# A change to a kernel

A Trainium2 kernel in Tile for eight cores. Each change is traced through the code before it is run; then its result is given, and at the end why.

## The inputs

From the reference program:

~~~python
kernel_name = 'mk_metaformer_d2_conv_nchw2048_r4_70dbf0'
~~~

The reference program's inputs, by name, type and shape, before any split over the cores:

~~~text
x: bfloat16 [4, 512, 16, 16]
L0_conv_w1: bfloat16 [64, 512]
L0_conv_b1: bfloat16 [64]
L0_conv_w2: bfloat16 [64, 512]
L0_conv_b2: bfloat16 [64]
L0_conv_w3: bfloat16 [512, 512]
L0_conv_b3: bfloat16 [512]
L0_conv_alpha: bfloat16 [1]
L0_ffn_ln_weight: bfloat16 [512]
L0_ffn_router_weight: bfloat16 [512, 16]
L0_ffn_gate_up_proj: bfloat16 [16, 512, 2048]
L0_ffn_down_proj: bfloat16 [16, 1024, 512]
L0_ffn_shared_gate_w: bfloat16 [512, 1024]
L0_ffn_shared_up_w: bfloat16 [512, 1024]
L0_ffn_shared_down_w: bfloat16 [1024, 512]
L1_conv_W: bfloat16 [512, 512, 9, 1]
L1_conv_b: bfloat16 [512]
L1_ffn_w1: bfloat16 [1408, 512]
L1_ffn_w2: bfloat16 [1408, 512]
L1_ffn_w3: bfloat16 [512, 1408]
~~~

## The kernel

This version passes the check below. Lines that stand in the diff are not repeated here, as marked.

~~~python
import concourse.bass as bass
# ... lines 2 to 7 stand in the diff
GROUPS = [list(range(8))]
ALL = ("core_a", "core_b", "hbm")
CAP = 56
# ... lines 11 to 17 stand in the diff
        "x": (("core_a", "core_b"), None, None, None),
        "L1_conv_W": (ALL, None, None, None),
        "L1_ffn_w1": (ALL, None),
        "L1_ffn_w2": (ALL, None),
        "L1_ffn_w3": (ALL, None),
    }
def kernel(tc, ins, outs):
    nc = tc.nc
    from contextlib import ExitStack
# ... lines 27 to 39 stand in the diff
    A.dma_start(out=w12[0:64, :], in_=ins["L0_conv_w1"][:, :])
    A.dma_start(out=w12[64:128, :], in_=ins["L0_conv_w2"][:, :])
    w3n = cp.tile([128, 4, 512], BF, name="w3n")
    SP.dma_start(out=w3n[:], in_=ins["L0_conv_w3"][:, :].rearrange("(o p) c -> p o c", p=128))
    b12 = cp.tile([128, 128], BF, name="b12")
    SP.dma_start(out=b12[:, 0:64], in_=ins["L0_conv_b1"][:].partition_broadcast(128))
    SP.dma_start(out=b12[:, 64:128], in_=ins["L0_conv_b2"][:].partition_broadcast(128))
    b3 = cp.tile([128, 512], BF, name="b3")
    SP.dma_start(out=b3[:], in_=ins["L0_conv_b3"][:].partition_broadcast(128))
    alpha = cp.tile([128, 1], BF, name="alpha")
    SP.dma_start(out=alpha[:], in_=ins["L0_conv_alpha"][:].partition_broadcast(128))
    lnw = cp.tile([128, 4], BF, name="lnw")
    SP.dma_start(out=lnw[:], in_=ins["L0_ffn_ln_weight"][:].rearrange("(k p) -> p k", p=128))
    rw = cp.tile([128, 4, 16], BF, name="rw")
    SP.dma_start(out=rw[:], in_=ins["L0_ffn_router_weight"][:, :].rearrange("(k p) e -> p k e", p=128))
    spid = SP.partition_id()
    gu, dn = ins["L0_ffn_gate_up_proj"], ins["L0_ffn_down_proj"]
    wg, wd = [], []
    for e in range(2):
        wg.append(cp.tile([128, 4, 2048], BF, name=f"wg{e}"))
        wd.append(cp.tile([128, 8, 512], BF, name=f"wd{e}"))
    def load_gu(e):
        src = gu[bass.ds(spid * 2 + e, 1)].rearrange("o (k p) f -> p (o k) f", p=128)
        return [SP.dma_start(out=wg[e][:, 0:2, :], in_=src[:, 0:2, :]),
                SP.dma_start(out=wg[e][:, 2:4, :], in_=src[:, 2:4, :])]
    def load_dn(e):
        src = dn[bass.ds(spid * 2 + e, 1)].rearrange("o (k p) f -> p (o k) f", p=128)
        return SP.dma_start(out=wd[e][:], in_=src)
    load_gu(0)
    sg_w = cp.tile([128, 4, 1024], BF, name="sg_w")
    SP.dma_start(out=sg_w[:], in_=ins["L0_ffn_shared_gate_w"][:, :].rearrange("(k p) f -> p k f", p=128))
    su_w = cp.tile([128, 4, 1024], BF, name="su_w")
    SP.dma_start(out=su_w[:], in_=ins["L0_ffn_shared_up_w"][:, :].rearrange("(k p) f -> p k f", p=128))
    load_dn(0)
    brow = cp.tile([128, 512], BF, name="brow")
    P.memset(brow[:], 0.0)
    sd_w = cp.tile([128, 8, 512], BF, name="sd_w")
    wcv = cp.tile([64, 4608], BF, name="wcv")
    f1 = cp.tile([88, 2, 512], BF, name="f1")
    f2 = cp.tile([88, 2, 512], BF, name="f2")
    f3 = cp.tile([64, 1408], BF, name="f3")
    def late_loads(after):
        def ld(d):
            for one in after:
                tc.add_manual_dep(d.ins, one.ins.name, mybir.DependencyInfo(mybir.DependencyClass.Sync, mybir.DependencyReason.DATA), reason="load behind the dispatch")
        ld(SP.dma_start(out=f1[:], in_=ins["L1_ffn_w1"][:, :].rearrange("(a p) c -> p a c", p=88)))
        ld(SP.dma_start(out=f2[:], in_=ins["L1_ffn_w2"][:, :].rearrange("(a p) c -> p a c", p=88)))
        ld(SP.dma_start(out=f3[:], in_=ins["L1_ffn_w3"][:, :]))
        ld(SP.dma_start(out=wcv[:], in_=ins["L1_conv_W"].rearrange("o c k u -> o (c k u)")))
        ld(SP.dma_start(out=brow[0:1, :], in_=ins["L1_conv_b"][:].unsqueeze(0)))
        for d in load_gu(1):
            ld(d)
        ld(load_dn(1))
        ld(SP.dma_start(out=sd_w[:], in_=ins["L0_ffn_shared_down_w"][:, :].rearrange("(k p) f -> p k f", p=128)))
    ident = cp.tile([128, 128], BF, name="ident")
    P.memset(ident[:], 1.0)
    P.affine_select(out=ident[:], in_=ident[:], compare_op=ALU.is_equal, fill=0.0, base=0,
                    pattern=[[-1, 128]], channel_multiplier=1)
    negm = cp.tile([128, 128], BF, name="negm")
    V.memset(negm[:], -1.0 / 512)
    ones = cp.tile([128, 128], BF, name="ones")
    V.memset(ones[:], 1.0)
    tri = cp.tile([128, 128], BF, name="tri")
    P.memset(tri[:], 1.0)
    P.affine_select(out=tri[:], in_=tri[:], compare_op=ALU.is_ge, fill=0.0, base=0,
                    pattern=[[1, 128]], channel_multiplier=-1)
    iot = cp.tile([128, CAP], BF, name="iot")
# ... lines 107 to 121 stand in the diff
    for half in range(2):
        off = (vp % 2) * 8 if half == 0 else 8 - (vp % 2) * 8
        V.tensor_tensor(
            out=xcen[:, half].rearrange("p k (h w) -> p k h w", w=8),
            in0=xcv[:, :, :, bass.ds(off, 8)],
# ... lines 127 to 144 stand in the diff
    rr = cp.tile([128, 2], F32, name="rr")
    junk = cp.tile([128, 512], BF, name="junk")
    for half in range(2):
        p = pst(BF)
        for k in range(4):
            tr(p[:, k * 128:(k + 1) * 128], xcen[:, half, k, :])
        pT.append(p)
        A.activation(junk[:], p[:, 0:512], AF.Square, accum_out=ssq[:, half:half + 1])
        q = pst()
        lo = 64 * half
# ... lines 155 to 162 stand in the diff
    pA = pst()
    for k in range(4):
        T.matmul(pA[:], xcen[:, 0, k, :], w3T[:, k, :], start=k == 0, stop=k == 3)
    z = cp.tile([128, 192], BF, name="z")
    V.scalar_tensor_tensor(out=z[:, 0:128], in0=pE[0][:, 0:128], scalar=rr[:, 0:1], in1=b12[:], op0=ALU.mult, op1=ALU.add)
    V.scalar_tensor_tensor(out=z[:, 128:192], in0=pE[1][:, 64:128], scalar=rr[:, 1:2], in1=b12[:, 64:128], op0=ALU.mult, op1=ALU.add)
    pz = pst(BF)
    for i in range(3):
        tr(pz[0:64, i * 128:(i + 1) * 128], z[:, i * 64:(i + 1) * 64])
    eT = cp.tile([64, 384], BF, name="eT")
    V.tensor_scalar(out=eT[:], in0=pz[0:64, 0:384], scalar1=0.0, scalar2=None, op0=ALU.max)
    psc = pst()
    T.matmul(psc[:, 0:256], eT[:, 0:128], eT[:, 128:384], start=True, stop=True)
    nmx = cp.tile([128, 1], F32, name="nmx")
    V.tensor_reduce(out=nmx[:], in_=psc[:, 0:256], axis=AX.X, op=ALU.max, negate=True)
    U = cp.tile([128, 256], BF, name="U")
    usum = cp.tile([128, 1], F32, name="usum")
    A.activation(U[:], psc[:, 0:256], AF.Exp, bias=nmx[:], accum_out=usum[:])
    Vt = cp.tile([128, 2, 512], BF, name="Vt")
    for half in range(2):
        A.activation(Vt[:, half, :], pT[half][:, 0:512], AF.Copy, scale=rr[:, half:half + 1])
    xa = cp.tile([128, 512], F32, name="xa")
    V.scalar_tensor_tensor(out=xa[:], in0=pA[:], scalar=rr[:, 0:1], in1=b3[:], op0=ALU.mult, op1=ALU.add)
    xb = cp.tile([128, 512], F32, name="xb")
    V.scalar_tensor_tensor(out=xb[:], in0=xa[:], scalar=0.0, in1=pX[:, 0:512], op0=ALU.max, op1=ALU.add)
    pU = pst(BF)
    for i in range(2):
        tr(pU[:, i * 128:(i + 1) * 128], U[:, i * 128:(i + 1) * 128])
    UT = cp.tile([128, 256], BF, name="UT")
    V.tensor_copy(UT[:], pU[:, 0:256])
    coef = cp.tile([128, 1], F32, name="coef")
    V.reciprocal(coef[:], usum[:])
    V.tensor_tensor(out=coef[:], in0=coef[:], in1=alpha[:], op=ALU.mult)
    pO = pst()
    for i in range(2):
        T.matmul(pO[:], UT[:, i * 128:(i + 1) * 128], Vt[:, i, :], start=i == 0, stop=i == 1)
    x1 = cp.tile([128, 512], F32, name="x1")
    V.scalar_tensor_tensor(out=x1[:], in0=pO[:], scalar=coef[:], in1=xb[:], op0=ALU.mult, op1=ALU.add)
    def stats(src, mulv, addv, nm):
        st = cp.tile([128, 6], F32, name=f"st{nm}")
# ... lines 203 to 212 stand in the diff
    V.tensor_scalar(out=xh[:], in0=x1[:], scalar1=mv[:, 0:1], scalar2=rho[:], op0=ALU.subtract, op1=ALU.mult)
    ph = pst(BF)
    for k in range(4):
        tr(ph[:, k * 128:(k + 1) * 128], xh[:, k * 128:(k + 1) * 128])
    xnT = cp.tile([128, 4, 128], BF, name="xnT")
    V.tensor_tensor(out=xnT[:], in0=ph[:, 0:512].rearrange("p (k t) -> p k t", k=4),
                    in1=lnw[:].unsqueeze(2).to_broadcast([128, 4, 128]), op=ALU.mult)
# ... lines 220 to 225 stand in the diff
    V.tensor_scalar(out=mask[:], in0=pl[:, 0:16], scalar1=m8[:, 3:4], scalar2=None, op0=ALU.is_ge)
    pc = pst()
    T.matmul(pc[:, 0:16], tri[:], mask[:], start=True, stop=True)
    posm = cp.tile([128, 16], BF, name="posm")
    V.tensor_tensor(out=posm[:], in0=pc[:, 0:16], in1=mask[:], op=ALU.mult)
    Sm = cp.tile([128, 2, 8, CAP], BF, name="Sm")
# ... lines 232 to 237 stand in the diff
                        in1=posv[:, e, :].unsqueeze(2).to_broadcast([128, 8, CAP]), op=ALU.is_equal)
        s = cp.tile([128, 8, 4 * CAP], BF, name=f"xs{e}")
        for k in range(4):
            pg = pst()
            T.matmul(pg[:, 0:NS], xh[:, k * 128:(k + 1) * 128], Sm[:, e].rearrange("t d s -> t (d s)"), start=True, stop=True)
            dst = s[:, :, k * CAP:(k + 1) * CAP]
            src = pg[:, 0:NS].rearrange("p (d s) -> p d s", d=8)
            if k % 2:
                V.tensor_scalar(out=dst, in0=src, scalar1=lnwf[:, k:k + 1], scalar2=None, op0=ALU.mult)
            else:
                A.activation(dst, src, AF.Copy, scale=lnwf[:, k:k + 1])
        xs.append(s)
        xr.append(cp.tile([128, 8, 4 * CAP], BF, name=f"xr{e}"))
    with tc.collective(replica_groups=GROUPS, shared_outs=[xr[0][:], xr[1][:]], sems=2) as cc:
        incs = [cc.remote_dma_broadcast_einops(xr[e][:], xs[e][:], remote_sem=cc.sems[e], rearrange="R P S f -> S P R f")
                for e in range(2)]
        for e in range(2):
            cc.wait_inc(cc.sems[e], incs[e], acquire=[xr[e][:]])
        late_loads(cc.triggers)
    lg = cp.tile([128, 20], F32, name="lg")
    V.memset(lg[:, 16:20], BIG)
    V.tensor_copy(lg[:, 0:16], pl[:, 0:16])
    nm8 = cp.tile([128, 1], F32, name="nm8")
    V.tensor_scalar(out=nm8[:], in0=m8[:, 0:1], scalar1=-1.0, scalar2=None, op0=ALU.mult)
    tie = cp.tile([128, 2], F32, name="tie")
    V.tensor_reduce(out=tie[:, 0:1], in_=mask[:], axis=AX.X, op=ALU.add)
    V.tensor_reduce(out=tie[:, 1:2], in_=posm[:], axis=AX.X, op=ALU.max)
    V.tensor_scalar(out=tie[:, 0:1], in0=tie[:, 0:1], scalar1=4.5, scalar2=None, op0=ALU.is_gt)
    bad = cp.tile([128, 1], BF, name="bad")
    V.scalar_tensor_tensor(out=bad[:], in0=tie[:, 1:2], scalar=CAP + 0.5, in1=tie[:, 0:1], op0=ALU.is_gt, op1=ALU.max)
    pb = pst()
    T.matmul(pb[0:1, 0:1], bad[:], ones[:, 0:1], start=True, stop=True)
    flag = cp.tile([1, 1], mybir.dt.int32, name="flag")
    V.tensor_copy(flag[:], pb[0:1, 0:1])
    ex = cp.tile([128, 16], F32, name="ex")
    exs = cp.tile([128, 1], F32, name="exs")
    A.activation(ex[:], lg[:, 0:16], AF.Exp, bias=nm8[:], accum_out=exs[:])
    rs = cp.tile([128, 1], F32, name="rs")
    V.reciprocal(rs[:], exs[:])
    V.tensor_scalar(out=ex[:], in0=ex[:], scalar1=rs[:], scalar2=None, op0=ALU.mult)
    keep = cp.tile([128, 1], F32, name="keep")
    V.tensor_scalar(out=keep[:], in0=tie[:, 0:1], scalar1=-1.0, scalar2=1.0, op0=ALU.mult, op1=ALU.add)
# ... lines 280 to 310 stand in the diff
            i0 = cc.remote_dma_broadcast_einops(sumr[:], sums[:], remote_sem=cc.sems[0], repeat="R p f -> S p R f")
# ... lines 312 to 320 stand in the diff
        P.memset(onesf[:], 1.0)
        pq = pst()
        T.matmul(pq[:, 0:4], onesf[:], sumt[:], start=True, stop=True)
        wsc = cp.tile([128, 4], F32, name="wsc")
        V.tensor_scalar(out=wsc[:], in0=pq[:, 0:4], scalar1=1.0 / (1408 * 512), scalar2=1e-5, op0=ALU.mult, op1=ALU.max)
        wiv = cp.tile([128, 4], F32, name="wiv")
        V.reciprocal(wiv[:], wsc[:])
        wqs = [cp.tile([128, 704], BF, name=f"wqs{j}") for j in range(3)]
        for j, (src, n, m) in enumerate(((f1, 88, 1024), (f2, 88, 1024), (f3, 64, 1408))):
# ... lines 330 to 352 stand in the diff
            V.tensor_tensor(out=SA[:, e].rearrange("t m d p -> t d m p"), in0=Sm[:, e].rearrange("t d (m p) -> t d m p", m=4),
                            in1=affv[:, e, :].unsqueeze(2).unsqueeze(3).to_broadcast([128, 8, 4, PC]), op=ALU.mult)
        AT = cp.tile([MR, 8, 128], BF, name="AT", tag="Vt")
        pw = pst(BF)
        for e in range(2):
            for m in range(4):
                j = e * 4 + m
# ... lines 360 to 365 stand in the diff
        for i in range(8):
            pg, pu = pst(), pst()
            rhs = [xr[e][:, :, k * CAP:(k + 1) * CAP] for k in range(4)]
            for k in range(4):
                T.matmul(pg[:, 0:NS], wg[e][:, k, i * 128:(i + 1) * 128], rhs[k], start=k == 0, stop=k == 3)
            for k in range(4):
                T.matmul(pu[:, 0:NS], wg[e][:, k, 1024 + i * 128:1024 + (i + 1) * 128], rhs[k], start=k == 0, stop=k == 3)
            sl = wk.tile([128, NS], BF, name="slm", tag="sl")
            A.activation(sl[:], pg[:, 0:NS], AF.Silu)
# ... lines 375 to 380 stand in the diff
            for m in range(4):
                py = pst()
                for i in range(8):
                    T.matmul(py[0:MR, :], h[:, i, m * MR:(m + 1) * MR], wd[e][:, i, :], start=i == 0, stop=i == 7)
                if m % 2:
                    V.tensor_copy(ys[:, m, :], py[0:MR, :])
                    inc = cc.remote_dma_broadcast_einops(y[m // 2][:], ys[:, m - 1:m + 1, :], remote_sem=cc.sems[m // 2],
                                                         rearrange="R (S p) m f -> S (R p) m f")
                else:
                    A.copy(ys[:, m, :], py[0:MR, :])
# ... lines 391 to 433 stand in the diff
        for g in range(2):
            V.tensor_scalar(out=dst[:, 2 * g:2 * g + 2, :], in0=sl_(g, k), scalar1=0.0, scalar2=None, op0=ALU.max)
    def step(k, src):
        for kp, g in ((0, 0), (0, 1), (1, 0), (1, 1)):
            for kk in range(2):
                kb = 2 * kp + kk
                for ml in range(2):
# ... lines 441 to 485 stand in the diff
    for c in range(4):
        pg, pu = pst(), pst()
        for j, p in ((0, pg), (1, pu)):
            for k in range(4):
                o = k * 176
                T.matmul(p[:, 0:352], qT[:, k, :], wq[j][:, 2 * c:2 * c + 2, o:o + 176], start=k == 0, stop=k == 3)
        sl = wk.tile([128, 352], F32, name="slf", tag="sl")
# ... lines 493 to 544 stand in the diff
~~~

## The check

Each version is built for the chip and then run in the instruction-level simulator with its race detector on. The run must end, and the outputs must be finite and agree with the reference within bounds. A version can fail by a data race, a semaphore race, a deadlock, NaN or inf, wrong values, a read of memory that it has not written, or a refusal by the build. The simulator fills memory that was never written with NaN and refuses most reads of bytes that still belong to an earlier tile. Tile gives a tile its slot at its first write; tiles of one tag take their slots in the order in which the code first writes them, while other ready work may be reordered; a deadlock over slots is found when the kernel is built.

## Change 1, to the kernel above

~~~diff
--- before.py
+++ after.py
@@ -2,6 +2,7 @@
 from concourse import mybir
 F32 = mybir.dt.float32
 BF = mybir.dt.bfloat16
+F16 = mybir.dt.float16
 AF = mybir.ActivationFunctionType
 ALU = mybir.AluOpType
 AX = mybir.AxisListType
@@ -11,7 +12,7 @@
 PC = CAP // 4
 NS = 8 * CAP
 MR = 8 * PC
-MAGIC = 12582912.0
+OFF16 = 1536.0
 BIG = 3.0e38
 def input_shard_spec():
     return {
@@ -27,13 +28,16 @@
     with ExitStack() as stack:
         cp = stack.enter_context(tc.sbuf_pool(name="cp", bufs=1))
         wk = stack.enter_context(tc.sbuf_pool(name="wk", bufs=3))
-        ps = stack.enter_context(tc.psum_pool(name="ps", bufs=8))
-        _emit(tc, nc, ins, outs, cp, wk, ps)
-def _emit(tc, nc, ins, outs, cp, wk, ps):
+        ps = stack.enter_context(tc.psum_pool(name="ps", bufs=6))
+        hold = stack.enter_context(tc.psum_pool(name="hold", bufs=2))
+        _emit(tc, nc, ins, outs, cp, wk, ps, hold)
+def _emit(tc, nc, ins, outs, cp, wk, ps, hold):
     V, A, P, T, SP = nc.vector, nc.scalar, nc.gpsimd, nc.tensor, nc.sync
     def pst(dt=F32):
         n = 512 if dt is F32 else 1024
         return ps.tile([128, n], dt, name="ps", tag="ps")
+    def hst():
+        return hold.tile([128, 512], F32, name="hold", tag="hold")
     xc = cp.tile([128, 4, 256], BF, name="xc")
     SP.dma_start(out=xc[:], in_=ins["x"][0].rearrange("(k p) h w -> p k (h w)", p=128))
     w12 = cp.tile([128, 512], BF, name="w12")
@@ -107,15 +111,21 @@
     P.iota(iot[:], pattern=[[1, CAP]], base=1, channel_multiplier=0, allow_small_or_imprecise_dtypes=True)
     nhalf = cp.tile([128, 1], F32, name="nhalf")
     P.memset(nhalf[:], -0.5)
+    off16 = cp.tile([128, 1], F32, name="off16")
+    P.memset(off16[:], OFF16)
+    identh = cp.tile([128, 128], F16, name="identh")
+    P.tensor_copy(identh[:], ident[:])
     def rsqrt(dst, src):
         P.tensor_tensor(out=dst, in0=src, in1=nhalf[:], op=ALU.pow)
     def tr(out, in_):
         T.transpose(out, in_, ident[0:in_.shape[0], 0:in_.shape[0]])
+    def trh(out, in_):
+        T.transpose(out, in_, identh[:])
     pm = pst()
     for k in range(4):
         T.matmul(pm[:, 0:256], negm[:], xc[:, k, :], start=k == 0, stop=k == 3)
     vp = V.partition_id()
-    ap_ = A.partition_id()
+    pp = P.partition_id()
     xcv = xc[:].rearrange("p k (h w) -> p k h w", w=16)
     pmv = pm[:, 0:256].rearrange("p (h w) -> p h w", w=16)
     xcen = cp.tile([128, 2, 4, 128], BF, name="xcen")
@@ -127,18 +137,12 @@
             in1=pmv[:, :, bass.ds(off, 8)].unsqueeze(1).to_broadcast([128, 4, 16, 8]),
             op=ALU.add)
     xo = cp.tile([128, 4, 128], BF, name="xo")
-    A.copy(xo[:].rearrange("p k (h w) -> p k h w", w=8), xcv[:, :, :, bass.ds((ap_ % 2) * 8, 8)])
+    P.tensor_copy(xo[:].rearrange("p k (h w) -> p k h w", w=8), xcv[:, :, :, bass.ds((pp % 2) * 8, 8)])
     w12T = cp.tile([128, 4, 128], BF, name="w12T")
     pw = pst(BF)
     for k in range(4):
         tr(pw[:, k * 128:(k + 1) * 128], w12[:, k * 128:(k + 1) * 128])
     A.copy(w12T[:].rearrange("p k d -> p (k d)"), pw[:, 0:512])
-    w3T = cp.tile([128, 4, 512], BF, name="w3T")
-    for k in range(4):
-        pw = pst(BF)
-        for o in range(4):
-            tr(pw[:, o * 128:(o + 1) * 128], w3n[:, o, k * 128:(k + 1) * 128])
-        A.copy(w3T[:, k, :], pw[:, 0:512])
     pT = []
     pE = []
     ssq = cp.tile([128, 2], F32, name="ssq")
@@ -155,8 +159,14 @@
         for k in range(4):
             T.matmul(q[:, lo:128], xcen[:, half, k, :], w12T[:, k, lo:128], start=k == 0, stop=k == 3)
         pE.append(q)
-    V.tensor_scalar(out=rr[:], in0=ssq[:], scalar1=1.0 / 512, scalar2=1e-6, op0=ALU.mult, op1=ALU.add)
+    P.tensor_scalar(out=rr[:], in0=ssq[:], scalar1=1.0 / 512, scalar2=1e-6, op0=ALU.mult, op1=ALU.add)
     P.tensor_tensor(out=rr[:], in0=rr[:], in1=nhalf[:].to_broadcast([128, 2]), op=ALU.pow)
+    w3T = cp.tile([128, 4, 512], BF, name="w3T")
+    for k in range(4):
+        pw = pst(BF)
+        for o in range(4):
+            tr(pw[:, o * 128:(o + 1) * 128], w3n[:, o, k * 128:(k + 1) * 128])
+        A.copy(w3T[:, k, :], pw[:, 0:512])
     pX = pst(BF)
     for k in range(4):
         tr(pX[:, k * 128:(k + 1) * 128], xo[:, k, :])
@@ -203,10 +213,9 @@
         V.bn_stats(st[:], src)
         mv = cp.tile([128, 2], F32, name=f"mv{nm}")
         V.bn_aggr(mv[:], st[:])
-        rv = cp.tile([128, 1], F32, name=f"rv{nm}")
-        V.tensor_scalar(out=rv[:], in0=mv[:, 1:2], scalar1=mulv, scalar2=addv, op0=ALU.mult, op1=ALU.add)
         rh = cp.tile([128, 1], F32, name=f"rh{nm}")
-        rsqrt(rh[:], rv[:])
+        P.tensor_scalar(out=rh[:], in0=mv[:, 1:2], scalar1=mulv, scalar2=addv, op0=ALU.mult, op1=ALU.add)
+        rsqrt(rh[:], rh[:])
         return mv, rh
     mv, rho = stats(x1[:], 1.0 + 1e-6, 1e-11, "b")
     xh = cp.tile([128, 512], BF, name="xh")
@@ -220,6 +229,21 @@
     pl = pst()
     for k in range(4):
         T.matmul(pl[:, 0:16], xnT[:, k, :], rw[:, k, :], start=k == 0, stop=k == 3)
+    hsT = cp.tile([128, 8, 128], BF, name="hsT")
+    def shared_mm(i):
+        b = hst()[:].rearrange("p (j u t) -> p j u t", u=2, t=128)
+        first = True
+        for j in range(2):
+            for u, wt in ((0, sg_w), (1, su_w)):
+                for k in range(4):
+                    c = (2 * i + j) * 128
+                    T.matmul(b[:, j, u], wt[:, k, c:c + 128], xnT[:, k, :], start=first, stop=k == 3, skip_group_check=True)
+                    first = False
+        return b
+    def shared_evac(i, b):
+        sl = wk.tile([128, 2, 128], BF, name="sl", tag="sl")
+        A.activation(sl[:], b[:, :, 0], AF.Silu)
+        V.tensor_tensor(out=hsT[:, 2 * i:2 * i + 2, :], in0=b[:, :, 1], in1=sl[:], op=ALU.mult)
     m8 = cp.tile([128, 8], F32, name="m8")
     V.max(m8[:], pl[:, 0:16])
     mask = cp.tile([128, 16], BF, name="mask")
@@ -232,6 +256,7 @@
     posv = posm[:].rearrange("t (d e) -> t e d", e=2)
     lnwf = cp.tile([128, 4], F32, name="lnwf")
     V.tensor_copy(lnwf[:], lnw[:])
+    sh = [shared_mm(i) for i in range(2)]
     xs, xr = [], []
     for e in range(2):
         V.tensor_tensor(out=Sm[:, e], in0=iot[:].unsqueeze(1).to_broadcast([128, 8, CAP]),
@@ -280,31 +305,31 @@
     aff = cp.tile([128, 16], F32, name="aff")
     V.scalar_tensor_tensor(out=aff[:], in0=ex[:], scalar=keep[:], in1=mask[:], op0=ALU.mult, op1=ALU.mult)
     affv = aff[:].rearrange("t (d e) -> t e d", e=2)
-    hsT = cp.tile([128, 8, 128], BF, name="hsT")
-    for i in range(8):
-        pg, pu = pst(), pst()
-        for k in range(4):
-            T.matmul(pg[:, 0:128], sg_w[:, k, i * 128:(i + 1) * 128], xnT[:, k, :], start=k == 0, stop=k == 3)
-        for k in range(4):
-            T.matmul(pu[:, 0:128], su_w[:, k, i * 128:(i + 1) * 128], xnT[:, k, :], start=k == 0, stop=k == 3)
-        sl = wk.tile([128, 128], BF, name="sl", tag="sl")
-        A.activation(sl[:], pg[:, 0:128], AF.Silu)
-        V.tensor_tensor(out=hsT[:, i, :], in0=pu[:, 0:128], in1=sl[:], op=ALU.mult)
+    for i in range(2):
+        shared_evac(i, sh[i])
+    for i in range(2, 4):
+        shared_evac(i, shared_mm(i))
+    x1hl = cp.tile([128, 2, 512], BF, name="x1hl", tag="xcen")
+    P.tensor_copy(x1hl[:, 0], x1[:])
+    P.tensor_tensor(out=x1hl[:, 1], in0=x1[:], in1=x1hl[:, 0], op=ALU.subtract)
     W = {}
-    def weight_prep():
+    def prep_sums():
         wsel = cp.tile([64, 512], BF, name="wsel")
         P.tensor_copy(wsel[:], wcv[:].rearrange("o (c k) -> o c k", k=9)[:, :, 4])
-        pw = pst(BF)
-        for k in range(4):
-            tr(pw[:, k * 64:(k + 1) * 64], wsel[:, k * 128:(k + 1) * 128])
-        wms = cp.tile([128, 256], BF, name="wms")
-        V.tensor_copy(wms[:], pw[:, 0:256])
         sums = cp.tile([128, 4], F32, name="sums")
         P.memset(sums[:], 0.0)
         jk = cp.tile([128, 1408], BF, name="jk")
         A.activation(jk[0:88, 0:1024], f1[:].rearrange("p a c -> p (a c)"), AF.Abs, accum_out=sums[0:88, 0:1])
         A.activation(jk[0:88, 0:1024], f2[:].rearrange("p a c -> p (a c)"), AF.Abs, accum_out=sums[0:88, 1:2])
         A.activation(jk[0:64, :], f3[:], AF.Abs, accum_out=sums[0:64, 2:3])
+        W.update(wsel=wsel, sums=sums)
+    def prep_exchange():
+        wsel, sums = W["wsel"], W["sums"]
+        pw = pst(BF)
+        for k in range(4):
+            tr(pw[:, k * 64:(k + 1) * 64], wsel[:, k * 128:(k + 1) * 128])
+        wms = cp.tile([128, 256], BF, name="wms")
+        V.tensor_copy(wms[:], pw[:, 0:256])
         wmr = cp.tile([128, 8, 256], BF, name="wmr")
         sumr = cp.tile([128, 8, 4], F32, name="sumr")
         with tc.collective(replica_groups=GROUPS, stream="w", shared_outs=[wmr[:], sumr[:]], sems=2) as cc:
@@ -312,9 +337,9 @@
             i1 = cc.remote_dma_broadcast_einops(wmr[:], wms[:], remote_sem=cc.sems[1], repeat="R p f -> S p R f")
             cc.wait_inc(cc.sems[0], i0, acquire=[sumr[:]])
             cc.wait_inc(cc.sems[1], i1, acquire=[wmr[:]])
-        wmT = cp.tile([128, 4, 512], BF, name="wmT")
-        for k in range(4):
-            P.tensor_copy(wmT[:, k, :].rearrange("p (r o) -> p r o", r=8), wmr[:, :, k * 64:(k + 1) * 64])
+        W.update(wmr=wmr, sumr=sumr)
+    def prep_scale():
+        wmr, sumr = W["wmr"], W["sumr"]
         sumt = cp.tile([128, 4], F32, name="sumt")
         V.tensor_reduce(out=sumt[:], in_=sumr[:].rearrange("p r f -> p f r"), axis=AX.X, op=ALU.add)
         onesf = cp.tile([128, 128], F32, name="onesf")
@@ -330,23 +355,31 @@
             fl = src[:].rearrange("p a c -> p (a c)") if j < 2 else src[:]
             V.tensor_scalar(out=fl, in0=fl, scalar1=wiv[0:n, j:j + 1], scalar2=192.0, op0=ALU.mult, op1=ALU.add)
             V.tensor_scalar(out=fl, in0=fl, scalar1=191.0, scalar2=193.0, op0=ALU.max, op1=ALU.min)
-        for j, src in ((0, f1), (1, f2)):
-            pw = pst(BF)
+        wmT = cp.tile([128, 4, 512], BF, name="wmT")
+        for k in range(4):
+            P.tensor_copy(wmT[:, k, :].rearrange("p (r o) -> p r o", r=8), wmr[:, :, k * 64:(k + 1) * 64])
+        W.update(wsc=wsc, wqs=wqs, wmT=wmT)
+    def prep_quant(j):
+        wqs = W["wqs"]
+        pw = pst(BF)
+        if j < 2:
+            src = (f1, f2)[j]
             for k in range(4):
                 for a in range(2):
                     tr(pw[:, k * 176 + a * 88:k * 176 + a * 88 + 88], src[:, a, k * 128:(k + 1) * 128])
-            V.tensor_scalar(out=wqs[j][:], in0=pw[:, 0:704], scalar1=-192.0, scalar2=None, op0=ALU.add)
-        pw = pst(BF)
-        for k in range(11):
-            tr(pw[:, k * 64:(k + 1) * 64], f3[:, k * 128:(k + 1) * 128])
-        V.tensor_scalar(out=wqs[2][:], in0=pw[:, 0:704], scalar1=-192.0, scalar2=None, op0=ALU.add)
+        else:
+            for k in range(11):
+                tr(pw[:, k * 64:(k + 1) * 64], f3[:, k * 128:(k + 1) * 128])
+        V.tensor_scalar(out=wqs[j][:], in0=pw[:, 0:704], scalar1=-192.0, scalar2=None, op0=ALU.add)
+    def prep_send():
+        wqs = W["wqs"]
         wq = [cp.tile([128, 8, 704], BF, name=f"wq{j}", tag=("wg0", "wq1", "wq2")[j]) for j in range(3)]
         with tc.collective(replica_groups=GROUPS, stream="w", shared_outs=[w[:] for w in wq], sems=3) as cc:
             incs = [cc.remote_dma_broadcast_einops(wq[j][:], wqs[j][:], remote_sem=cc.sems[j],
                                                    repeat="R p f -> S p R f") for j in range(3)]
             for j in range(3):
                 cc.wait_inc(cc.sems[j], incs[j], acquire=[wq[j][:]])
-        W.update(wq=wq, wmT=wmT, wsc=wsc)
+        W.update(wq=wq)
     def combine_prep():
         SA = cp.tile([128, 2, 4, 8, PC], BF, name="SA")
         for e in range(2):
@@ -360,6 +393,8 @@
                 tr(pw[0:MR, j * 128:(j + 1) * 128], SA[:, e, m].rearrange("t d p -> t (d p)"))
         V.tensor_copy(AT[:].rearrange("s j t -> s (j t)"), pw[0:MR, 0:1024])
         W.update(AT=AT)
+    between = {(0, 1): [prep_sums], (0, 4): [prep_exchange], (1, 0): [prep_scale], (1, 1): [lambda: prep_quant(0)],
+               (1, 2): [lambda: prep_quant(1)], (1, 3): [lambda: prep_quant(2), prep_send], (1, 4): [combine_prep]}
     yr = []
     for e in range(2):
         h = cp.tile([128, 8, NS], BF, name=f"h{e}")
@@ -375,6 +410,8 @@
             V.tensor_tensor(out=h[:, i].rearrange("q (m r p) -> q r m p", m=4, r=8),
                             in0=pu[:, 0:NS].rearrange("q (r m p) -> q r m p", m=4, r=8),
                             in1=sl[:].rearrange("q (r m p) -> q r m p", m=4, r=8), op=ALU.mult)
+            for part in between.get((e, i), ()):
+                part()
         ys = cp.tile([MR, 4, 512], BF, name=f"ys{e}", tag=("w3n", "w3T")[e])
         y = [cp.tile([MR, 2, 512], BF, name=f"yr{e}{j}", tag=("xs0", "xa", "xs1", "xb")[2 * e + j]) for j in range(2)]
         with tc.collective(replica_groups=GROUPS, shared_outs=[y[0][:], y[1][:]], sems=2) as cc:
@@ -391,43 +428,44 @@
             for j in range(2):
                 cc.wait_inc(cc.sems[j], inc, acquire=[y[j][:]])
         yr.append(y)
-        if e == 0:
-            weight_prep()
-            combine_prep()
     wq, wmT, wsc, AT = W["wq"], W["wmT"], W["wsc"], W["AT"]
-    pf = pst()
+    pf = hst()
     for i in range(8):
         T.matmul(pf[:], hsT[:, i, :], sd_w[:, i, :], start=i == 0, stop=False)
-    for e in range(2):
-        for m in range(4):
-            T.matmul(pf[:], AT[:, e * 4 + m, :], yr[e][m // 2][:, m % 2, :], start=False, stop=e == 1 and m == 3)
-    x2 = cp.tile([128, 512], F32, name="x2", tag="xcen")
-    V.tensor_tensor(out=x2[:], in0=pf[:], in1=x1[:], op=ALU.add)
-    mv, rho = stats(x2[:], 1.0, 1e-6, "c")
-    xl = cp.tile([128, 512], BF, name="xl")
-    V.tensor_scalar(out=xl[:], in0=x2[:], scalar1=mv[:, 0:1], scalar2=rho[:], op0=ALU.subtract, op1=ALU.mult)
-    pl = pst(BF)
-    for k in range(4):
-        tr(pl[:, k * 128:(k + 1) * 128], xl[:, k * 128:(k + 1) * 128])
-    XT = cp.tile([128, 4, 128], BF, name="XT")
-    V.tensor_copy(XT[:].rearrange("p k t -> p (k t)"), pl[:, 0:512])
-    x2l = cp.tile([128, 512], F32, name="x2l", tag="xa")
-    P.tensor_tensor(out=x2l[:], in0=x2[:], in1=xl[:], op=ALU.add)
-    R = cp.tile([128, 4, 16, 8], BF, name="R")
-    S = cp.tile([128, 4, 16, 8], BF, name="S")
-    P.memset(R[:, :, 0, :], 0.0)
-    P.memset(S[:, :, 15, :], 0.0)
-    XTv = XT[:].rearrange("p k (j two w) -> p k two j w", two=2, w=8)
+    for i in range(2):
+        T.matmul(pf[:], ident[:], x1hl[:, i], start=False, stop=False)
     zb = [[pst(), pst()], [pst(), pst()]]
     zv = [[zb[g][q][:, 0:128].rearrange("p (m j w) -> p m j w", m=2, w=8) for q in range(2)] for g in range(2)]
     for q in (1, 0):
         for g in range(2):
             for ml in range(2):
                 mb = 2 * g + ml
-                o = zb[g][q][:, ml * 64:(ml + 1) * 64]
-                T.matmul(o, brow[:, mb * 128:(mb + 1) * 128], ones[:, 0:64], start=ml == 0, stop=False, skip_group_check=True)
-                for k in range(4):
-                    T.matmul(o, wmT[:, k, mb * 128:(mb + 1) * 128], XTv[:, k, 1 - q], start=False, stop=False, skip_group_check=True)
+                T.matmul(zb[g][q][:, ml * 64:(ml + 1) * 64], brow[:, mb * 128:(mb + 1) * 128], ones[:, 0:64],
+                         start=ml == 0, stop=False, skip_group_check=True)
+    for e in range(2):
+        for m in range(4):
+            T.matmul(pf[:], AT[:, e * 4 + m, :], yr[e][m // 2][:, m % 2, :], start=False, stop=e == 1 and m == 3)
+    mv, rho = stats(pf[:], 1.0, 1e-6, "c")
+    xl = cp.tile([128, 512], BF, name="xl")
+    V.tensor_scalar(out=xl[:], in0=pf[:], scalar1=mv[:, 0:1], scalar2=rho[:], op0=ALU.subtract, op1=ALU.mult)
+    pl = pst(BF)
+    for k in range(4):
+        tr(pl[:, k * 128:(k + 1) * 128], xl[:, k * 128:(k + 1) * 128])
+    XT = cp.tile([128, 4, 128], BF, name="XT")
+    plv = pl[:, 0:512].rearrange("p (k t) -> p k t", k=4)
+    V.tensor_copy(XT[:, :, 0:16], plv[:, :, 0:16])
+    V.tensor_copy(XT[:, :, 16:128], plv[:, :, 16:128])
+    R = cp.tile([128, 4, 16, 8], BF, name="R")
+    S = cp.tile([128, 4, 16, 8], BF, name="S")
+    P.memset(R[:, :, 0, :], 0.0)
+    P.memset(S[:, :, 15, :], 0.0)
+    XTv = XT[:].rearrange("p k (j two w) -> p k two j w", two=2, w=8)
+    def pre(q, j0, j1):
+        for k in range(4):
+            for g in range(2):
+                for ml in range(2):
+                    T.matmul(zv[g][q][:, ml, j0:j1, :], wmT[:, k, (2 * g + ml) * 128:(2 * g + ml + 1) * 128],
+                             XTv[:, k, 1 - q, j0:j1, :], start=False, stop=False, skip_group_check=True)
     def sl_(g, k):
         return zv[g][k % 2][:, :, (k - 1) // 2, :]
     def relu(k, dst):
@@ -441,45 +479,101 @@
                     mb = 2 * g + ml
                     T.matmul(sl_(g, k)[:, ml, :], wmT[:, kb, mb * 128:(mb + 1) * 128], src[:, kb, :],
                              start=False, stop=False, skip_group_check=True)
-    for k in range(1, 16):
+    pre(1, 0, 1)
+    relu(1, R[:, :, 1, :])
+    pre(0, 0, 1)
+    step(2, R[:, :, 1, :])
+    relu(2, R[:, :, 2, :])
+    pre(1, 1, 8)
+    step(3, R[:, :, 2, :])
+    relu(3, R[:, :, 3, :])
+    pre(0, 1, 8)
+    step(4, R[:, :, 3, :])
+    x2f = cp.tile([128, 512], F32, name="x2f", tag="xs0")
+    A.activation(x2f[:], pf[:], AF.Copy)
+    x2l = cp.tile([128, 512], F32, name="x2l", tag="xa")
+    P.tensor_tensor(out=x2l[:], in0=x2f[:], in1=xl[:], op=ALU.add)
+    x2hl = cp.tile([128, 2, 512], BF, name="x2hl", tag="xb")
+    P.tensor_copy(x2hl[:, 0], x2l[:])
+    P.tensor_tensor(out=x2hl[:, 1], in0=x2l[:], in1=x2hl[:, 0], op=ALU.subtract)
+    nsum = cp.tile([128, 1], F32, name="nsum")
+    jx = cp.tile([128, 1024], BF, name="jx", tag="xs1")
+    A.activation(jx[:], x2hl[:].rearrange("p a c -> p (a c)"), AF.Copy, scale=-1.0 / 512, accum_out=nsum[:])
+    nhl = cp.tile([128, 2], BF, name="nhl")
+    P.tensor_copy(nhl[:, 0:1], nsum[:])
+    P.tensor_tensor(out=nhl[:, 1:2], in0=nsum[:], in1=nhl[:, 0:1], op=ALU.subtract)
+    X3T = hst()
+    pN = hst()
+    pR = pst()
+    def acc_x3t(src, first):
+        for k in range(4):
+            T.matmul(X3T[:, k * 128:(k + 1) * 128], src[:, k * 128:(k + 1) * 128], ident[:],
+                     start=first and k == 0, stop=False, skip_group_check=True)
+    def acc_states(src):
+        for k in range(4):
+            T.matmul(X3T[:, k * 128:(k + 1) * 128], ident[:], src[:, k].rearrange("p h w -> p (h w)"),
+                     start=False, stop=False, skip_group_check=True)
+    def acc_mean(src, last):
+        for k in range(4):
+            T.matmul(pN[:, 0:1], src[:, k].rearrange("p h w -> p (h w)"), negm[:, 0:1],
+                     start=False, stop=last and k == 3, skip_group_check=True)
+    def acc_tok(src, last):
+        for k in range(4):
+            T.matmul(pR[:, k * 128:(k + 1) * 128], src[:, k].rearrange("p h w -> p (h w)"), ident[:],
+                     start=False, stop=last and k == 3, skip_group_check=True)
+    def acc_init():
+        T.matmul(pR[:], ident[:], x2hl[:, 0], start=True, stop=False, skip_group_check=True)
+    def acc_init2():
+        T.matmul(pR[:], ident[:], x2hl[:, 1], start=False, stop=False, skip_group_check=True)
+        for i in range(2):
+            T.matmul(pN[:, 0:1], ident[:], nhl[:, i:i + 1], start=i == 0, stop=False, skip_group_check=True)
+    extra = {11: lambda: acc_x3t(x2hl[:, 0], True), 10: lambda: acc_x3t(x2hl[:, 1], False),
+             9: lambda: acc_init(), 8: lambda: acc_init2(), 6: lambda: acc_states(R),
+             5: lambda: acc_mean(R, False), 4: lambda: acc_tok(R, False)}
+    for k in range(4, 16):
         relu(k, R[:, :, k, :])
         step(k + 1, R[:, :, k, :])
     relu(16, S[:, :, 14, :])
     for hh in range(13, -1, -1):
         step(hh + 2, S[:, :, hh + 1, :])
         relu(hh + 2, S[:, :, hh, :])
-    pR = pst()
-    first = True
-    for src in (R, S):
-        for k in range(4):
-            T.matmul(pR[:, k * 128:(k + 1) * 128], src[:, k].rearrange("p h w -> p (h w)"), ident[:],
-                     start=first, stop=False, skip_group_check=True)
-            first = False
-    x3 = cp.tile([128, 512], F32, name="x3", tag="xb")
-    V.tensor_tensor(out=x3[:], in0=pR[:], in1=x2l[:], op=ALU.add)
-    mv, rho = stats(x3[:], 1.0 + 1e-6, 1e-11, "d")
+        if hh in extra:
+            extra[hh]()
+    acc_mean(S, True)
+    acc_tok(S, True)
+    nmean = cp.tile([128, 1], F32, name="nmean")
+    V.tensor_copy(nmean[:], pN[:, 0:1])
     xd = cp.tile([128, 512], F32, name="xd", tag="xc")
-    V.tensor_scalar(out=xd[:], in0=x3[:], scalar1=mv[:, 0:1], scalar2=None, op0=ALU.subtract)
+    V.tensor_scalar(out=xd[:, 0:256], in0=pR[:, 0:256], scalar1=nmean[:], scalar2=None, op0=ALU.add)
+    A.activation(xd[:, 256:512], pR[:, 256:512], AF.Identity, bias=nmean[:])
     mx = cp.tile([128, 1], F32, name="mx")
     V.tensor_reduce(out=mx[:], in_=xd[:], axis=AX.X, op=ALU.max, apply_absolute_value=True)
-    def qscale(mx, rho, nm):
-        d = cp.tile([128, 1], F32, name=f"d{nm}")
-        V.tensor_scalar(out=d[:], in0=mx, scalar1=rho, scalar2=1e-5, op0=ALU.mult, op1=ALU.max)
+    acc_states(S)
+    def kappa(mx, floor, nm):
         kap = cp.tile([128, 1], F32, name=f"kap{nm}")
-        V.reciprocal(kap[:], d[:])
-        V.tensor_scalar(out=kap[:], in0=kap[:], scalar1=rho, scalar2=127.0, op0=ALU.mult, op1=ALU.mult)
-        return d, kap
-    d1, kap = qscale(mx[:], rho[:], "1")
-    V.tensor_scalar(out=xd[:], in0=xd[:], scalar1=kap[:], scalar2=MAGIC, op0=ALU.mult, op1=ALU.add)
-    q1 = cp.tile([128, 512], BF, name="q1")
-    V.tensor_scalar(out=q1[:], in0=xd[:], scalar1=-MAGIC, scalar2=-32.0, op0=ALU.add, op1=ALU.max)
+        V.tensor_scalar(out=kap[:], in0=mx, scalar1=floor, scalar2=1.0 / 127, op0=ALU.max, op1=ALU.mult)
+        V.reciprocal(kap[:], kap[:])
+        return kap
+    def inv_rms(src, mulv, addv, nm):
+        rh = cp.tile([128, 1], F32, name=f"rh{nm}")
+        P.tensor_scalar(out=rh[:], in0=src, scalar1=mulv, scalar2=addv, op0=ALU.mult, op1=ALU.add)
+        rsqrt(rh[:], rh[:])
+        return rh
+    vs = cp.tile([128, 1], F32, name="vs")
+    A.activation(junk[:], xd[:], AF.Square, accum_out=vs[:])
+    rho = inv_rms(vs[:], (1.0 + 1e-6) / 512, 1e-11, "d")
+    kap = kappa(mx[:], 3.1622777e-11, "1")
+    q1 = cp.tile([128, 512], F16, name="q1")
+    V.tensor_scalar(out=q1[:], in0=xd[:], scalar1=kap[:], scalar2=OFF16, op0=ALU.mult, op1=ALU.add)
+    pq = pst(F16)
+    for k in range(4):
+        trh(pq[:, k * 128:(k + 1) * 128], q1[:, k * 128:(k + 1) * 128])
+    qT = cp.tile([128, 4, 128], BF, name="qT")
+    V.tensor_scalar(out=qT[:].rearrange("p k t -> p (k t)"), in0=pq[:, 0:512], scalar1=-OFF16, scalar2=-32.0, op0=ALU.add, op1=ALU.max)
+    d1 = cp.tile([128, 1], F32, name="d1")
+    V.tensor_scalar(out=d1[:], in0=mx[:], scalar1=rho[:], scalar2=1e-5, op0=ALU.mult, op1=ALU.max)
     ds_ = cp.tile([128, 2], F32, name="ds_")
     V.tensor_scalar(out=ds_[:], in0=wsc[:, 0:2], scalar1=d1[:], scalar2=1.0 / 127, op0=ALU.mult, op1=ALU.mult)
-    pq = pst(BF)
-    for k in range(4):
-        tr(pq[:, k * 128:(k + 1) * 128], q1[:, k * 128:(k + 1) * 128])
-    qT = cp.tile([128, 4, 128], BF, name="qT")
-    V.tensor_copy(qT[:].rearrange("p k t -> p (k t)"), pq[:, 0:512])
     hh_ = cp.tile([128, 1408], F32, name="hh_", tag="wcv")
     hss = cp.tile([128, 4], F32, name="hss")
     hmx = cp.tile([128, 4], F32, name="hmx")
@@ -493,52 +587,67 @@
         A.activation(sl[:], pg[:, 0:352], AF.Silu, scale=ds_[:, 0:1])
         hc = hh_[:, c * 352:(c + 1) * 352]
         V.scalar_tensor_tensor(out=hc, in0=pu[:, 0:352], scalar=ds_[:, 1:2], in1=sl[:], op0=ALU.mult, op1=ALU.mult)
+        V.tensor_reduce(out=hmx[:, c:c + 1], in_=hc, axis=AX.X, op=ALU.max, apply_absolute_value=True)
         A.activation(junk[:, 0:352], hc, AF.Square, accum_out=hss[:, c:c + 1])
-        V.tensor_reduce(out=hmx[:, c:c + 1], in_=hc, axis=AX.X, op=ALU.max, apply_absolute_value=True)
+    hm = cp.tile([128, 1], F32, name="hm")
+    V.tensor_reduce(out=hm[:], in_=hmx[:], axis=AX.X, op=ALU.max)
+    kap2 = kappa(hm[:], 1e-8, "2")
+    q2 = cp.tile([128, 1408], F16, name="q2", tag="jk")
+    q2T = cp.tile([128, 11, 128], BF, name="q2T", tag="wmr")
+    groups = ((0, 4), (4, 8), (8, 11))
+    for g in (0, 1, 2):
+        s = slice(groups[g][0] * 128, groups[g][1] * 128)
+        if g == 1:
+            A.activation(q2[:, s], hh_[:, s], AF.Identity, scale=kap2[:], bias=off16[:])
+        else:
+            V.tensor_scalar(out=q2[:, s], in0=hh_[:, s], scalar1=kap2[:], scalar2=OFF16, op0=ALU.mult, op1=ALU.add)
+    for c0, c1 in groups:
+        pq = pst(F16)
+        for k in range(c0, c1):
+            trh(pq[:, (k - c0) * 128:(k - c0 + 1) * 128], q2[:, k * 128:(k + 1) * 128])
+        V.tensor_scalar(out=q2T[:, c0:c1, :].rearrange("p k t -> p (k t)"), in0=pq[:, 0:(c1 - c0) * 128],
+                        scalar1=-OFF16, scalar2=-32.0, op0=ALU.add, op1=ALU.max)
     ht = cp.tile([128, 1], F32, name="ht")
     V.tensor_reduce(out=ht[:], in_=hss[:], axis=AX.X, op=ALU.add)
-    V.tensor_scalar(out=ht[:], in0=ht[:], scalar1=1.0 / 1408, scalar2=1e-6, op0=ALU.mult, op1=ALU.add)
-    rho2 = cp.tile([128, 1], F32, name="rho2")
-    rsqrt(rho2[:], ht[:])
-    hm = cp.tile([128, 1], F32, name="hm")
-    V.tensor_reduce(out=hm[:], in_=hmx[:], axis=AX.X, op=ALU.max)
-    d2, kap2 = qscale(hm[:], rho2[:], "2")
+    rho2 = inv_rms(ht[:], 1.0 / 1408, 1e-6, "e")
     dd = cp.tile([128, 1], F32, name="dd")
-    V.tensor_scalar(out=dd[:], in0=wsc[:, 2:3], scalar1=d2[:], scalar2=1.0 / 127, op0=ALU.mult, op1=ALU.mult)
-    q2 = cp.tile([128, 1408], BF, name="q2", tag="jk")
-    q2T = cp.tile([128, 11, 128], BF, name="q2T", tag="wmr")
-    for c0, c1 in ((0, 4), (4, 8), (8, 11)):
-        s = slice(c0 * 128, c1 * 128)
-        V.tensor_scalar(out=hh_[:, s], in0=hh_[:, s], scalar1=kap2[:], scalar2=MAGIC, op0=ALU.mult, op1=ALU.add)
-        V.tensor_scalar(out=q2[:, s], in0=hh_[:, s], scalar1=-MAGIC, scalar2=-32.0, op0=ALU.add, op1=ALU.max)
-        pq = pst(BF)
-        for k in range(c0, c1):
-            tr(pq[:, (k - c0) * 128:(k - c0 + 1) * 128], q2[:, k * 128:(k + 1) * 128])
-        A.copy(q2T[:, c0:c1, :].rearrange("p k t -> p (k t)"), pq[:, 0:(c1 - c0) * 128])
-    py = pst()
-    for k in range(11):
-        T.matmul(py[:], q2T[:, k, :], wq[2][:, :, k * 64:(k + 1) * 64], start=k == 0, stop=k == 10)
-    ot = cp.tile([128, 512], BF, name="ot")
-    V.scalar_tensor_tensor(out=ot[:], in0=py[:], scalar=dd[:], in1=x3[:], op0=ALU.mult, op1=ALU.add)
-    po = pst(BF)
-    for k in range(4):
-        tr(po[:, k * 128:(k + 1) * 128], ot[:, k * 128:(k + 1) * 128])
-    fs = cp.tile([128, 512], BF, name="fs")
-    V.tensor_copy(fs[:], po[:, 0:512])
-    fr = cp.tile([128, 8, 512], BF, name="fr", tag="sg_w")
-    with tc.collective(replica_groups=GROUPS, shared_outs=[fr[:]], sems=1) as cc:
-        inc = cc.remote_dma_broadcast_einops(fr[:], fs[:], remote_sem=cc.sems[0], repeat="R p f -> S p R f")
-        cc.wait_inc(cc.sems[0], inc, acquire=[fr[:]])
-    fo = cp.tile([128, 4, 4, 256], BF, name="fo", tag="su_w")
-    frv = fr[:].rearrange("p (n u) (k h w) -> p k u n h w", u=2, k=4, w=8)
+    V.tensor_scalar(out=dd[:], in0=hm[:], scalar1=rho2[:], scalar2=1e-5, op0=ALU.mult, op1=ALU.max)
+    V.tensor_scalar(out=dd[:], in0=wsc[:, 2:3], scalar1=dd[:], scalar2=1.0 / 127, op0=ALU.mult, op1=ALU.mult)
+    dg = cp.tile([128, 2, 128], BF, name="dg")
+    V.tensor_scalar(out=dg[:, 0], in0=ident[:], scalar1=dd[:], scalar2=None, op0=ALU.mult)
+    V.scalar_tensor_tensor(out=dg[:, 1], in0=ident[:], scalar=dd[:], in1=dg[:, 0], op0=ALU.mult, op1=ALU.subtract)
+    py = [pst(), pst()]
+    for h in range(2):
+        for cb in range(2):
+            for k in range(11):
+                T.matmul(py[h][:, cb * 128:(cb + 1) * 128], wq[2][:, 4 * h + 2 * cb:4 * h + 2 * cb + 2, k * 64:(k + 1) * 64], q2T[:, k, :],
+                         start=cb == 0 and k == 0, stop=k == 10, skip_group_check=True)
+        if h == 0:
+            pd = pst()
+            for i in range(2):
+                T.matmul(pd[:, 0:128], ones[:], dg[:, i], start=i == 0, stop=i == 1)
+            ddr = cp.tile([128, 128], F32, name="ddr")
+            A.copy(ddr[:], pd[:, 0:128])
+    fs = cp.tile([128, 2, 2, 128], BF, name="fs")
+    fr = [cp.tile([128, 8, 256], BF, name=f"fr{h}", tag=("sg_w", "su_w")[h]) for h in range(2)]
+    with tc.collective(replica_groups=GROUPS, shared_outs=[f[:] for f in fr], sems=2) as cc:
+        for h in range(2):
+            for cb in range(2):
+                t = wk.tile([128, 128], F32, name="t", tag="sl")
+                V.tensor_tensor(out=t[:], in0=py[h][:, cb * 128:(cb + 1) * 128], in1=ddr[:], op=ALU.mult)
+                V.tensor_tensor(out=fs[:, h, cb], in0=X3T[:, (2 * h + cb) * 128:(2 * h + cb + 1) * 128], in1=t[:], op=ALU.add)
+            inc = cc.remote_dma_broadcast_einops(fr[h][:], fs[:, h].rearrange("p a t -> p (a t)"), remote_sem=cc.sems[h],
+                                                 repeat="R p f -> S p R f")
+        for h in range(2):
+            cc.wait_inc(cc.sems[h], inc, acquire=[fr[h][:]])
+    fo = cp.tile([128, 4, 4, 256], BF, name="fo", tag="wg1")
     fov = fo[:].rearrange("p k n (h u w) -> p k u n h w", u=2, w=8)
     ov = outs[0][:, :, :, :].rearrange("n (k p) h w -> p k n (h w)", p=128)
     for k in range(4):
+        frv = fr[k // 2][:].rearrange("p (n u) (k h w) -> p k u n h w", u=2, k=2, w=8)
         for u in range(2):
-            if k == 3:
-                P.tensor_copy(fov[:, k, u], frv[:, k, u])
-            elif (2 * k + u) % 2:
-                A.copy(fov[:, k, u], frv[:, k, u])
+            if u:
+                A.copy(fov[:, k, u], frv[:, k % 2, u])
             else:
-                V.tensor_copy(fov[:, k, u], frv[:, k, u])
+                V.tensor_copy(fov[:, k, u], frv[:, k % 2, u])
         SP.dma_start(out=ov[:, k], in_=fo[:, k])
~~~

### Trace

1. Hunks in diff order.
- `F16` added; `MAGIC` becomes `OFF16 = 1536.0`.
- Pool `ps` goes 8 to 6 banks; new pool `hold` has 2 banks.
- New `off16`, `identh`, `trh`; `xo` copy moves from A to P.
- The `w3T` block moves behind `rr`; the two rsqrt affines move to P.
- Shared expert: 4 bank-sized groups in `hold`, two issued before dispatch; `x1hl` under tag `xcen`.
- `weight_prep` is split into `prep_*` parts, run through `between`.
- `pf` sits in `hold` and takes in x1; `zb` bias matmuls come earlier; `XT` is written in two pieces; `pre` runs in slices.
- `X3T`, `pN`, `pR` accumulate on TensorE; new tiles use tags xs0, xa, xb, xs1.
- Quantisation goes through fp16; `py` is channel-major; two `fr` halves use sg_w, su_w; `fo` uses wg1.

2. Do the PSUM pools fit? 6 + 2 = 8 tiles of 2 KiB. `pst(F16)` gives 1024 × 2 B = 2 KiB. That is 16 KiB per partition, exactly the eight banks.

3. Can `ps` with 6 slots lock up at the start? Held tiles are `pT[0]`, `pE[0]`, `pT[1]`, `pE[1]`. `pm` is released by `xcen`, the w12 `pw` by its copy, so the four w3T `pw` tiles rotate through two slots, each released by `A.copy(w3T[:, k, :]...)`. Then `pX` and `pA` fill all six. `pz` needs a slot: the two `z` instructions read `pE` with `rr` and `b12`, neither depending on `pz`, so they release two. `psc` takes the other. `pU` follows after `eT` releases `pz`; `pO` after `xa`, `xb` or `Vt`. No cycle.

4. Late `ps` use: four `zb`, then `pl`, then `pR`: six. The next, `pq`, needs `pl` (read by the two XT copies) or a `zb` bank (last read by one of the last two relus). `pR` is first written at hh = 9, before `pq`, matching call order. First writes of `py[0]`, `pd`, `py[1]` need three slots, free by then.

5. `hold` order: sh0, sh1, sh2, sh3, pf, X3T, pN. sh2 waits for `shared_evac(0)`, issued before `shared_mm(2)`. X3T (first write hh = 11) needs a shared bank. pN (first write hh = 8, `acc_init2`) needs `pf` gone: its readers are bn_stats, `xl` and `A.activation(x2f[:], pf[:], AF.Copy)`, all earlier in code and independent of pN. No cycle.

6. Are the accumulate flags right with several regions per bank? `shared_mm`: `start=first` on one of 16 matmuls. The Trainium skill's PSUM page says that such a start clears the bits of the whole bank and that later matmuls overwrite where the bit is clear. Regions (j,u) are 128 columns, disjoint; each first k overwrites, k = 1..3 add. X3T: start only at hh = 11, k = 0; k = 1..3 overwrite; hh = 10 and the states add. `pN` starts at i = 0, one column. `pR` starts at hh = 9 over 512 columns. `py[h]`: start at cb = 0, k = 0; cb = 1 overwrites. `zb`: start at ml = 0. All are consistent. X3T never has `stop=True`; the removed code read `pR` whose matmuls also had only `stop=False`, and the skill gives last_mm no effect.

7. Does the sliced scan see its inputs? `pre(1,0,1)` reads `XTv[:, k, 0, 0:1]`, columns 0–7 of `XT`, written by the 0:16 copy; relu(1) reads zv[g][1] row 0. `pre(0,0,1)` gives row 0 of q = 0, step(2) adds, relu(2). `pre(1,1,8)` precedes step(3); `pre(0,1,8)` precedes step(4). The loop resumes at k = 4 with relu(4), step(5). Last trip: k = 15, step(16), relu(16). Every row gets bias, XT and the step exactly once.

8. Are `R` and `S` complete at the accumulations? R rows 1–3 come from the unrolled part, 4–15 from the loop, 0 from memset; `acc_states(R)` runs at hh = 6. S rows 14..0 are all written before `acc_mean(S, True)`. `acc_states(S)` is the last X3T term and precedes the reads in `fs`.

9. Values. `nsum` is −mean of x2hl; each `negm` product adds −sum/512, so `pN` is −mean of x3. `pR + nmean` is x3 − mean. `vs*(1+1e-6)/512 + 1e-11` matches the old variance form. Floors: rho ≤ 1/sqrt(1e-11) = 3.16e5, so 1e-5/rho ≥ 3.16e-11; rho2 ≤ 1e3 gives 1e-8. Is 127/max(mx, floor) the old kappa? The old form is 127/max(mx, 1e-5/rho); it differs only for almost-zero rows.

10. fp16 rounding: 1536 ± 127 lies in 1024..2048 with spacing 1, so the fp16 store rounds to an integer; subtracting 1536 and the max with −32 give small integers exact in bf16. The transpose uses fp16 data, identity and output; four blocks are 512 elements, even and contiguous.

11. Output layout. `wq[2][:, 4h+2cb : +2, k*64:...]` gives 2 × 64 = 128 channels of block 2h + cb, matching X3T columns (2h+cb)*128. As a stationary operand it has two free dims, step 704. Is that legal? The operand encoding carries up to 4-D patterns, and the partition is dim 0. `ones.T @ dg` puts dd[t] in every row, hi plus lo. `frv` for k takes half k // 2 and block k % 2. This agrees with the earlier channel-major `fs`.

12. Operand rules: `py`×`ddr` and `X3T`+`t` each have one PSUM input; `shared_evac` likewise. Pool touches no PSUM: `x2l` reads `x2f` in SBUF, hence the ScalarE copy; `mv`, `ssq`, `vs` are SBUF. `pR` is read by V and A in one bank; Tile serialises that pair.

13. Tag reuse. x1hl in xcen: 2048 B each, xcen's last reads are pA and q. x2f (xs0), x2l (xa), jx (xs1), x2hl (xb) follow `yr`, whose last reads are the AT matmuls into `pf`, upstream of every new writer. q2T 2816 B into wmr 4096 B, after the `wmT` copies. `fo` 8192 B into wg1 16384 B, after the e = 1 matmuls. `fr` halves are 4096 B in 8192 B slots declared in `shared_outs`.

14. Collective order. w exchange at (0,4), y of e = 0, w send at (1,3), y of e = 1; none nests, since `between` runs before the y collective opens, and all cores run the same order. wq0 takes `wg0` after all e = 0 matmuls. `prep_sums` at (0,1) waits for f1, f2, f3 and wcv, loaded behind the dispatch triggers only. `W` keys: wsel and sums at (0,1), wmr and sumr at (0,4), wqs, wmT, wsc at (1,0), wq at (1,3), AT at (1,4): each is set before use. `wait_inc(cc.sems[h], inc)` uses the last `inc` for both; the two sends are the same kind of broadcast over the same groups, so equal counts.

15. Weighing: no fault stands. The riskiest accesses are `pN` taking the bank of `pf`, closed by `A.activation(x2f[:], pf[:], AF.Copy)` coming before `acc_init2`, and the two-dim stationary operand, whose builder check is not printed. The forecast is that the version passes.

Verdict before the run: it passes the check (chance of passing: 77 in 100).

### Result

The version was refused by the build.

~~~text
AssertionError: matmul: the stationary operand (lhsT) lowers to [[5632, 128], [704, 2], [1, 64]], which must be a [K, M] pattern with exactly one free dimension (got 3 dims including the partition dim); slice or rearrange lhsT so its free dims merge (the compiler back end: "RHS AP can only have one free dimension")
~~~

## Trying a fix

The build refuses a stationary operand with two free dims. `wq[2]` is `[128, 8, 704]`, so its row is 8 * 704 = 5632 elements, the `[5632, 128]` of the message. The slice `4 * h + 2 * cb:4 * h + 2 * cb + 2` gives `[704, 2]` and `k * 64:(k + 1) * 64` gives `[1, 64]`. The two cannot merge, because 704 is not 64. The change set this off by making `py` channel-major: the slice of `wq[2]` moved from the moving side to the stationary side. Step 11 saw the two dims but judged them legal. One repair is to put the 128 channels of each `k` side by side. A local copy into `[128, 11, 512]` does so and leaves the exchange as it is. The other printed stationary operands have one free dim, or merge to one as `R` and `S` do.

~~~diff
--- before.py
+++ after.py
@@ -503,4 +503,7 @@
     P.tensor_copy(nhl[:, 0:1], nsum[:])
     P.tensor_tensor(out=nhl[:, 1:2], in0=nsum[:], in1=nhl[:, 0:1], op=ALU.subtract)
+    w3c = cp.tile([128, 11, 512], BF, name="w3c", tag="wg1")
+    for k in range(11):
+        P.tensor_copy(w3c[:, k, :].rearrange("p (r o) -> p r o", r=8), wq[2][:, :, k * 64:(k + 1) * 64])
     X3T = hst()
     pN = hst()
@@ -621,5 +624,5 @@
         for cb in range(2):
             for k in range(11):
-                T.matmul(py[h][:, cb * 128:(cb + 1) * 128], wq[2][:, 4 * h + 2 * cb:4 * h + 2 * cb + 2, k * 64:(k + 1) * 64], q2T[:, k, :],
+                T.matmul(py[h][:, cb * 128:(cb + 1) * 128], w3c[:, k, (2 * h + cb) * 128:(2 * h + cb + 1) * 128], q2T[:, k, :],
                          start=cb == 0 and k == 0, stop=k == 10, skip_group_check=True)
         if h == 0:
~~~

Each stationary operand becomes 128 contiguous columns, starting at (2h + cb) * 128 = (4h + 2cb) * 64, so the channels are the same. `w3c` needs 11264 bytes in the 16384-byte slot of `wg1`, after the last expert matmul and before `fo`, so SBUF does not grow and no slot cycle arises. The copies wait for the count on `wq[2]`. The remaining risk is a later fault that the refusal hid, such as the fp16 path or the bounds on the values. Chance of passing: 80 in 100.

The patched version passed the check.

The run confirms the cause: with `w3c` as the stationary operand the build accepts the kernel and the outputs agree. The patch cures the fault and keeps the channel-major `py`. It adds eleven Pool copies, and `fo` now follows the `py` matmuls in the slot of `wg1`. The edits passed together, not each alone, and the patched version was not run on a chip.

## Why change 1 failed

The deciding rule comes from the build's message: a stationary operand is a `[K, M]` pattern with exactly one free dimension. Before the change the same kind of slice, `wq[2][:, :, k * 64:(k + 1) * 64]`, was the moving operand, where two free dims are accepted, and the stationary one was `q2T[:, k, :]`, a single contiguous run.

On a chip. The build refuses this version, so no program exists and nothing reaches a chip.

The trace in hindsight. Step 11 went wrong. It found the exact operand, "two free dims, step 704", asked whether it was legal, and closed with "The operand encoding carries up to 4-D patterns, and the partition is dim 0". That is a general statement about operand encoding; it was taken to cover the stationary operand without a line that says so. Step 15 named the operand again as a risk and still forecast a pass.

The printed code gave a warning: the other stationary operands whose layout is printed, such as `hsT[:, i, :]` and `xcen[:, half, k, :]`, are one contiguous run per partition, and `src[:, k].rearrange("p h w -> p (h w)")` even merges its free dims before use. Swapping the roles was therefore the place to doubt.

Step 12 checked PSUM inputs and Pool operands but no stationary pattern. Step 7's closing line is false: row 1 gets no `step` at all, row 16 gets one, and rows 2 to 15 get one in the forward pass and another in the backward pass, as before the change, so this did no harm.

To carry over. When a change swaps the two matmul operands, write out the new stationary operand's pattern as step and count pairs and check that its free dims merge into one. A two-level slice that served as the moving operand does not carry over unless its levels merge.
